# Two-layer graph network with segment softmax and segment sums over edges

A Trainium2 kernel in raw Bass, and a series of changes to it. Each change is traced through the code, then its result is given.

The kernel runs as a series of phases that project nodes, gather edge scores, normalise them with a segment softmax, sum messages per destination and finish each layer, with the large tensors handed between phases in DRAM. Within each batched phase, `staged` walks 98 batches of four 128-row tiles and gives each engine its stages at fixed lags, first unrolled, then in a `Fori` loop, then unrolled again. Buffers rotate over two or four slots chosen by `b.slot(n)`, and nearly every hand-over there is a semaphore count computed by `wait` from the batch index. `segment_sums` visits the tiles from last to first: a matmul with an equality matrix sums within each tile, a second one adds the row carried in `carry` through `brow`, and the result is scattered by index. A wait on a batch before the first one returns without waiting.

## The inputs

The reference program's inputs, by name, type and shape:

~~~text
x: float32 [50000, 128]
src: int32 [50000]
dst: int32 [50000]
edge_type_8: int32 [50000]
node_type_4: int32 [50000]
L0_gnn_W: float32 [128, 128]
L0_gnn_att_src: float32 [4, 32]
L0_gnn_att_dst: float32 [4, 32]
L0_gnn_bias: float32 [128]
L1_gnn_W_Q: float32 [4, 128, 128]
L1_gnn_W_K: float32 [4, 128, 128]
L1_gnn_W_V: float32 [4, 128, 128]
L1_gnn_W_edge: float32 [8, 128, 128]
L1_gnn_mu: float32 [8]
~~~

## The kernel

This version passes the check below. Parts that the changes do not touch are left out, as marked.

~~~python
from contextlib import ExitStack
import concourse.bass as bass
from concourse import mybir
P = 128
N = 50000
G = 4
NT = 392
NP = NT * P
NB = NT // G
U = 4
ROWS = G * P
K = 4
Q = NT // K
HEADS = 4
NTYPES = 4
ETYPES = 8
BIG = 1.0e30
SKIP = float(1 << 20)
F32 = mybir.dt.float32
I32 = mybir.dt.int32
U32 = mybir.dt.uint32
ALU = mybir.AluOpType
ACT = mybir.ActivationFunctionType
AX = mybir.AxisListType
# ... lines 25 to 27 left out
    def slot(self, n):
        return self.c % n
    def turn(self, n):
        return self.m * (U // n) + self.c // n
    def before(self, n):
        return Batch(self.m, self.c - n)
    def at(self, size, offset=0):
        return self.m * (U * size) + (self.c * size + offset)
def staged(eng, *stages):
    last_lag = max(lag for lag, _ in stages)
    first = -(-(U + last_lag) // U) * U
    turns = NB // U
    def step(n):
        for lag, work in stages:
            if 0 <= n - lag < NB:
                work(Batch((n - lag) // U, (n - lag) % U))
    for n in range(first):
        step(n)
    with eng.Fori(first // U, turns) as m:
        for r in range(U):
            for lag, work in stages:
                back = (r - lag) // U
                work(Batch(m + back if back else m, (r - lag) % U))
    for n in range(turns * U, NB + last_lag):
        step(n)
def wait(eng, sems, batch, per=1, part=None, apart=None):
    if isinstance(batch.m, int) and U * batch.m + batch.c < 0:
        return
    n = len(sems)
    eng.wait_ge(sems[batch.slot(n)], batch.turn(n) * per + (per if part is None else part))
    if apart is not None:
        eng.sem_inc(apart, 1)
# ... lines 60 to 75 left out
def layer_norm_scale(pool, b, mv, rstd, nmr, keep, mv_done, chain, nmr_done, turns):
# ... lines 77 to 80 left out
    pool.tensor_tensor(rstd[:, 1, :], rstd[:, 0, :], keep["power"][:, :], ALU.pow).then_inc(chain[0], 1)
    wait(pool, chain, b, 3, 3, apart=turns)
    pool.tensor_tensor(nmr[:, 1, :], nmr[:, 0, :], rstd[:, 1, :], ALU.mult).then_inc(nmr_done[0], 1)
def prepare(nc, sem, ident, d, keep):
    WX, WE, eps, power, sidx = keep["WX"], keep["WE"], keep["eps"], keep["power"], keep["sidx"]
    with ExitStack() as ctx:
        def sb(name, shape, dt=F32):
            return ctx.enter_context(nc.sbuf_tensor(name, shape, dt))
# ... lines 89 to 101 left out
        with nc.Block() as block:
            @block.sync
            def _(sp):
# ... lines 105 to 116 left out
                sp.wait_ge(brow_done, 1)
                sp.dma_start(d["brow"].rearrange("(k q) e -> q k e", k=K), brow[:, :, :]).then_inc(brow_st, 16)
                sp.wait_ge(brow_st, 16)
                sp.wait_ge(w_ld, 16 * 12)
            @block.gpsimd
            def _(pool):
                pool.memset(ones[:, :], 1.0).then_inc(ones_set, 1)
                pool.wait_ge(ones_set, 1)
                pool.affine_select(out=ident[:, :], in_=ones[:, :], compare_op=ALU.is_equal, fill=0.0,
                                   base=0, pattern=[[-1, P]], channel_multiplier=1).then_inc(id_set, 1)
                pool.memset(eps[:, :], 1e-5).then_inc(id_set, 1)
                pool.memset(power[:, :], -0.5).then_inc(id_set, 1)
                pool.wait_ge(id_set, 3)
            @block.vector
            def _(dve):
                dve.wait_ge(w_ld, 16 * 12)
                for i in range(2):
                    dve.tensor_tensor(prod[:, i, :], WX[:, 0:P], att[:, i, :], ALU.mult).then_inc(prod_done, 1)
                dve.wait_ge(prod_done, 2)
                dve.tensor_reduce(WX[:, P:P + 2 * HEADS], prod[:, :, :].rearrange("p i (h e) -> p (i h) e", h=HEADS),
                                  AX.X, ALU.add).then_inc(prep_done, 1)
                dve.tensor_scalar(mus[:, :], mus[:, :], float(P) ** -0.5, None, ALU.mult).then_inc(mus_done, 1)
                dve.wait_ge(mus_done, 1)
                for t in range(ETYPES):
                    dve.tensor_scalar(WE[:, t, :], wload[:, t, :], mus[:, t:t + 1], None, ALU.mult).then_inc(prep_done, 1)
                dve.tensor_tensor(same[:, :], dcol[:, :], dprev[:, :], ALU.is_equal).then_inc(same_done, 1)
                dve.wait_ge(same_done, 1)
                dve.scalar_tensor_tensor(out=sidx[:, :], in0=same[:, :], scalar=SKIP, in1=dcol[:, :],
                                         op0=ALU.mult, op1=ALU.add).then_inc(prep_done, 1)
                dve.tensor_tensor(brow[:, :, :], drow[:, :, 1:P + 1],
                                  drow[:, :, P + 1:P + 2].broadcast_to([Q, K, P]), ALU.is_equal).then_inc(brow_done, 1)
                dve.wait_ge(prep_done, ETYPES + 2)
def project_nodes(nc, one, ring, ident, d, keep):
    WX = keep["WX"]
    HA = P + HEADS
    with ExitStack() as ctx:
        def sb(n, name, shape, dt=F32):
            return [ctx.enter_context(nc.sbuf_tensor(f"n0_{name}{s}", shape, dt)) for s in range(n)]
# ... lines 155 to 158 left out
        psT = [ctx.enter_context(nc.psum_tensor(f"n0_psT{s}", [P, ROWS], F32)) for s in range(2)]
        psH = [ctx.enter_context(nc.psum_tensor(f"n0_psH{s}", [P, G, 256], F32)) for s in range(2)]
        x_ld, rows_st, drows_st = ring("n0_x_ld", 4), ring("n0_rows_st", 4), ring("n0_drows_st", 4)
        stat_done, mv_done, chain, nmr_done = one("n0_stat"), one("n0_mv"), one("n0_chain"), one("n0_nmr")
        h_done, t_done, hT_done, mm_done = one("n0_h"), one("n0_t"), one("n0_hT"), one("n0_mm")
        rows_done, ad_done, drows_done, turns = one("n0_rows"), one("n0_ad"), one("n0_drows"), one("n0_turns")[0]
        with nc.Block() as block:
            @block.sync
            def _(sp):
                def load(b):
                    wait(sp, h_done, b.before(4), G)
                    sp.dma_start(flat(x[b.slot(4)]), rows_of(d["x"], b.at(ROWS))).then_inc(x_ld[b.slot(4)], 16)
                def store(b):
                    wait(sp, rows_done, b)
                    sp.dma_start(parts_of(d["HA"], b.at(ROWS)), rows[b.slot(4)][:, :, 0:HA]).then_inc(rows_st[b.slot(4)], 16)
                def store_scores(b):
                    wait(sp, drows_done, b)
                    sp.dma_start(rows_of(d["D0"], b.at(ROWS)), flat(drows[b.slot(4)])).then_inc(drows_st[b.slot(4)], 16)
                staged(sp, (0, load), (3, store), (5, store_scores))
                all_landed(sp, rows_st, 16)
                all_landed(sp, drows_st, 16)
            @block.vector
            def _(dve):
                def moments(b):
                    wait(dve, x_ld, b, 16, apart=turns)
                    wait(dve, nmr_done, b.before(4), apart=turns)
                    layer_norm_stats(dve, b, x[b.slot(4)], stats[b.slot(4)], mv[b.slot(4)], stat_done, mv_done, turns)
                def turned(b):
                    wait(dve, t_done, b)
                    wait(dve, mm_done, b.before(2))
                    dve.tensor_copy(hT[b.slot(2)][:, :], psT[b.slot(2)][:, :]).then_inc(hT_done[0], 1)
                def self_scores(b):
# ... lines 191 to 193 left out
                    dve.tensor_copy(dr[:, :, 0:HEADS], r[:, :, HA:HA + HEADS]).then_inc(ad_done[0], 1)
                    dve.tensor_tensor(a[:, :, :], r[:, :, P:HA], r[:, :, HA:HA + HEADS], ALU.add).then_inc(ad_done[0], 1)
                    wait(dve, ad_done, b, 2)
                    dve.scalar_tensor_tensor(out=dr[:, :, HEADS:2 * HEADS], in0=a[:, :, :], scalar=0.2,
                                             in1=a[:, :, :], op0=ALU.mult, op1=ALU.max).then_inc(drows_done[0], 1)
                staged(dve, (0, moments), (2, turned), (4, self_scores))
            @block.gpsimd
            def _(pool):
                def scale(b):
                    wait(pool, h_done, b.before(4), G, apart=turns)
                    layer_norm_scale(pool, b, mv[b.slot(4)], rstd[b.slot(4)], nmr[b.slot(4)], keep, mv_done, chain,
                                     nmr_done, turns)
                staged(pool, (0, scale))
            @block.scalar
            def _(act):
                def normalise(b):
                    wait(act, nmr_done, b)
                    wait(act, t_done, b.before(2))
                    for g in range(G):
                        act.activation(h[b.slot(2)][:, g, :], x[b.slot(4)][:, g, :], ACT.Relu,
                                       bias=nmr[b.slot(4)][:, 1, g:g + 1],
                                       scale=rstd[b.slot(4)][:, 1, g:g + 1]).then_inc(h_done[0], 1)
                def products(b):
                    wait(act, mm_done, b)
                    wait(act, rows_st, b.before(4), 16)
                    wait(act, drows_done, b.before(4))
                    act.activation(rows[b.slot(4)][:, :, :], psH[b.slot(2)][:, :, 0:HA + HEADS],
                                   ACT.Copy).then_inc(rows_done[0], 1)
                staged(act, (0, normalise), (2, products))
            @block.tensor
            def _(pe):
                def turn(b):
                    wait(pe, hT_done, b.before(2))
                    for g in range(G):
                        wait(pe, h_done, b, G, g + 1)
                        mm = pe.transpose(psT[b.slot(2)][:, g * P:(g + 1) * P], h[b.slot(2)][:, g, :], ident[:, :])
                    mm.then_inc(t_done[0], 1)
                def project(b):
                    wait(pe, hT_done, b)
                    wait(pe, rows_done, b.before(2))
                    for g in range(G):
                        mm = pe.matmul(psH[b.slot(2)][:, g, 0:P + 2 * HEADS], hT[b.slot(2)][:, g * P:(g + 1) * P],
                                       WX[:, :], start=True, stop=True)
                    mm.then_inc(mm_done[0], 1)
                staged(pe, (0, turn), (1, project))
def gather_scores_0(nc, one, ring, d, keep):
    SC, SE = keep["SC"], keep["SE"]
    HA = P + HEADS
    with ExitStack() as ctx:
        def sb(n, name, shape, dt=F32):
            return [ctx.enter_context(nc.sbuf_tensor(f"a0_{name}{s}", shape, dt)) for s in range(n)]
# ... lines 245 to 250 left out
        with nc.Block() as block:
            @block.sync
            def _(sp):
                def load(b):
                    wait(sp, gathered, b.before(4), 16 * 2 * G)
                    sp.dma_start(idx[b.slot(4)][:, :], rows_of(d["edge_idx"], b.at(P), P, 1)).then_inc(idx_ld[b.slot(4)], 16)
                staged(sp, (0, load))
            @block.scalar
            def _(act):
                act.wait_ge(zero_set, 1)
                def store(b):
                    act.dma_start(rows_of(d["T0"], b.at(ROWS)), zero[:, :]).then_inc(zeros_st[b.slot(4)], 16)
                    act.dma_start(rows_of(d["T1"], b.at(ROWS)), zero[:, 0:G * (P + 1)]).then_inc(zeros_st[b.slot(4)], 16)
                    wait(act, gathered, b, 16 * 2 * G)
                    act.dma_start(parts_of(d["M"], b.at(ROWS)), srow[b.slot(4)][:, :, 0:P]).then_inc(msg_st[b.slot(4)], 16)
                staged(act, (0, store))
                all_landed(act, msg_st, 16)
                all_landed(act, zeros_st, 32)
            @block.gpsimd
            def _(pool):
                def gather(b):
                    i = idx[b.slot(4)]
                    wait(pool, idx_ld, b, 16, apart=turns)
                    wait(pool, msg_st, b.before(4), 16, apart=turns)
                    wait(pool, sc_done, b.before(4), 2, apart=turns)
                    for g in range(G):
                        pool.indirect_dma_start(srow[b.slot(4)][:, g, :], None, d["HA"][:, :], bass.IndirectOffsetOnAxis(
                            ap=i[:, g:g + 1], axis=0)).then_inc(gathered[b.slot(4)], 16)
                        pool.indirect_dma_start(drow[b.slot(4)][:, g, :], None, d["D0"][:, :], bass.IndirectOffsetOnAxis(
                            ap=i[:, G + g:G + g + 1], axis=0)).then_inc(gathered[b.slot(4)], 16)
                staged(pool, (0, gather))
            @block.vector
            def _(dve):
                dve.memset(zero[:, :], 0.0).then_inc(zero_set, 1)
                def score(b):
                    sr, dr, r = srow[b.slot(4)], drow[b.slot(4)], raw[b.slot(2)]
                    tiles = bass.ds(b.at(G), G)
                    wait(dve, gathered, b, 16 * 2 * G)
                    dve.tensor_tensor(r[:, :, :], sr[:, :, P:HA], dr[:, :, 0:HEADS], ALU.add).then_inc(raw_done[0], 1)
                    dve.tensor_copy(SE[:, :, tiles].rearrange("p h g -> p g h"),
                                    dr[:, :, HEADS:2 * HEADS]).then_inc(sc_done[0], 1)
                    wait(dve, raw_done, b)
                    dve.scalar_tensor_tensor(out=SC[:, :, tiles].rearrange("p h g -> p g h"), in0=r[:, :, :],
                                             scalar=0.2, in1=r[:, :, :], op0=ALU.mult,
                                             op1=ALU.max).then_inc(sc_done[0], 1)
                staged(dve, (0, score))
def segment_softmax(nc, sem, ident, d, H, SC, SE, least, tag):
    with ExitStack() as ctx:
        def sb(name, shape, dt=F32):
            return ctx.enter_context(nc.sbuf_tensor(f"{tag}_{name}", shape, dt))
# ... lines 301 to 310 left out
        ps = [ctx.enter_context(nc.psum_tensor(f"{tag}_ps{i}", [P, 512], F32)) for i in range(8)]
        names = ("ld", "flag", "far", "mx", "turned", "row", "scan", "end_t", "end", "carry", "in_t", "in", "scan2",
                 "max", "least", "back", "sub", "exp")
        S = {n: sem(f"{tag}_{n}") for n in names}
        with nc.Block() as block:
            @block.sync
            def _(sp):
                sp.dma_start(drow[:, :, :], d["dst_rows"].rearrange("(k q) e -> q k e", k=K)).then_inc(S["ld"], 16)
                for i in range(2):
                    sp.dma_start(ends[:, i, :], d["dst_ends"][i:i + 1, :].broadcast_to([H, NT + 1])).then_inc(S["ld"], 16)
                sp.wait_ge(S["ld"], 48)
            @block.vector
            def _(dve):
# ... lines 324 to 326 left out
                for i in range(2):
                    dve.tensor_tensor(far[:, i, :, :], drow[:, :, 1:P + 1], drow[:, :, 2 * i:2 * i + P],
                                      ALU.not_equal).then_inc(S["flag"], 1)
                    dve.tensor_tensor(tile_far[:, i, :], ends[:, i, 1:NT + 1], ends[:, i, 0:NT],
                                      ALU.not_equal).then_inc(S["flag"], 1)
                dve.memset(carry[:, 0, 0:1], -BIG).then_inc(S["flag"], 1)
                dve.memset(carry[:, 1, NT:NT + 1], -BIG).then_inc(S["flag"], 1)
                dve.wait_ge(S["flag"], 6)
                dve.tensor_scalar(far[:, :, :, :], far[:, :, :, :], -BIG, None, ALU.mult).then_inc(S["far"], 1)
                dve.tensor_scalar(tile_far[:, :, :], tile_far[:, :, :], -BIG, None, ALU.mult).then_inc(S["far"], 1)
                dve.wait_ge(S["far"], 2)
                def scans(k, h, start):
# ... lines 339 to 343 left out
                for k in range(K):
                    dve.wait_ge(S["row"], k + 1)
                    for h in range(H):
                        for ins in scans(k, h, (-BIG, -BIG)):
                            ins.then_inc(S["scan"], 1)
                dve.wait_ge(S["end"], 2)
                dve.tensor_tensor_scan(carry[:, 0, 1:NT + 1], tile_far[:, 0, :], tile_end[:, 0, :], -BIG, op0=ALU.add,
                                       op1=ALU.max).then_inc(S["carry"], 1)
                dve.tensor_tensor_scan(carry[:, 1, 0:NT][:, ::-1], tile_far[:, 1, ::-1], tile_end[:, 1, ::-1], -BIG,
                                       op0=ALU.add, op1=ALU.max).then_inc(S["carry"], 1)
                dve.wait_ge(S["in"], 1)
                for k in range(K):
# ... lines 356 to 359 left out
                dve.wait_ge(S["scan2"], 2 * K * H)
                dve.tensor_tensor(row[:, :, :, :], scan[0][:, :, :, :], scan[1][:, :, :, :], ALU.max).then_inc(S["max"], 1)
                if least is not None:
                    dve.wait_ge(S["max"], 1)
                    dve.tensor_scalar(row[:, :, :, :], row[:, :, :, :], least, None, ALU.max).then_inc(S["least"], 1)
                dve.wait_ge(S["back"], 1)
                for h in range(H):
                    dve.tensor_tensor(SC[:, h, :], SC[:, h, :], ps[h][:, 0:NT], ALU.subtract).then_inc(S["sub"], 1)
                    if SE is not None:
                        dve.tensor_tensor(SE[:, h, :], SE[:, h, :], ps[h][:, 0:NT], ALU.subtract).then_inc(S["sub"], 1)
            @block.tensor
            def _(pe):
# ... lines 372 to 378 left out
                for i in range(2):
# ... lines 380 to 382 left out
                    mm.then_inc(S["end_t"], 1)
                pe.wait_ge(S["carry"], 2)
                for i in range(2):
                    for k in range(K):
                        mm = pe.transpose(ps[6][0:Q, (i * K + k) * H:(i * K + k + 1) * H],
                                          carry[:, i, k * Q + i:(k + 1) * Q + i], ident[0:H, 0:H])
                mm.then_inc(S["in_t"], 1)
                pe.wait_ge(S["max"] if least is None else S["least"], 1)
                for h in range(H):
                    for k in range(K):
# ... lines 393 to 395 left out
            def _(act):
                for k in range(K):
                    act.wait_ge(S["turned"], k + 1)
                    act.activation(row[:, k, :, :].rearrange("q h e -> q (h e)"), ps[k][0:Q, 0:H * P],
                                   ACT.Copy).then_inc(S["row"], 1)
                for i in range(2):
                    act.wait_ge(S["end_t"], i + 1)
                    act.activation(tile_end[:, i, :], ps[4 + i][0:H, 0:NT], ACT.Copy).then_inc(S["end"], 1)
                act.wait_ge(S["in_t"], 1)
                act.activation(carry_in[:, :, :].rearrange("q i c -> q (i c)"), ps[6][0:Q, 0:2 * K * H],
                               ACT.Copy).then_inc(S["in"], 1)
                n = H * (2 if SE is not None else 1)
                act.wait_ge(S["sub"], n)
                act.activation(SC[:, :, :], SC[:, :, :], ACT.Exp).then_inc(S["exp"], 1)
                if SE is not None:
                    act.activation(SE[:, :, :], SE[:, :, :], ACT.Exp).then_inc(S["exp"], 1)
                act.wait_ge(S["exp"], 2 if SE is not None else 1)
def segment_sums(nc, one, ring, d, keep, H, EX, WS, table, tag):
    W = P + H
    WT = W + (H if WS is not None else 0)
    C = P // H
    outs = G + (1 if WS is not None else 0)
    with ExitStack() as ctx:
        def sb(n, name, shape, dt=F32):
            return [ctx.enter_context(nc.sbuf_tensor(f"{tag}_{name}{s}", shape, dt)) for s in range(n)]
        m, drow, brow = sb(4, "m", [P, G, P]), sb(4, "drow", [P, G, P], I32), sb(4, "brow", [1, ROWS])
        adj, msg, carry = sb(2, "adj", [P, G, P]), sb(2, "msg", [P, G, W]), sb(4, "carry", [1, G, W])
        out, idx, dcol = sb(4, "out", [P, G, WT]), sb(4, "idx", [P, G], U32), sb(1, "dcol", [P, NT], I32)[0]
        ps = [[ctx.enter_context(nc.psum_tensor(f"{tag}_ps{s}{g}", [P, 512], F32)) for g in range(G)] for s in range(2)]
        ld, scat = ring(f"{tag}_ld", 4), ring(f"{tag}_scat", 4)
        msg_done, adj_done, idx_done, own_done = one(f"{tag}_msg"), one(f"{tag}_adj"), one(f"{tag}_idx"), one(f"{tag}_own")
        sum_done, carry_done, out_done = one(f"{tag}_sum"), one(f"{tag}_carry"), one(f"{tag}_out")
        dcol_ld, zero_set, turns = one(f"{tag}_dcol_ld")[0], one(f"{tag}_zero")[0], one(f"{tag}_turns")[0]
        LAST = NT - G
        with nc.Block() as block:
            @block.sync
            def _(sp):
                sp.dma_start(dcol[:, :], d["dst_cols"][0, :, :]).then_inc(dcol_ld, 16)
                def load(b):
                    s, row0 = b.slot(4), b.at(-ROWS, LAST * P)
                    wait(sp, msg_done, b.before(4), 2, apart=turns)
                    wait(sp, adj_done, b.before(4), apart=turns)
                    wait(sp, sum_done, b.before(4), G, apart=turns)
                    sp.dma_start(flat(m[s]), rows_of(d["M"], row0)).then_inc(ld[s], 16)
                    sp.dma_start(flat(drow[s]), d["dst_flat"][0:1, bass.ds(row0, ROWS)].broadcast_to([P, ROWS])).then_inc(ld[s], 16)
                    sp.dma_start(brow[s][:, :], d["brow_flat"][0:1, bass.ds(row0, ROWS)]).then_inc(ld[s], 16)
                staged(sp, (0, load))
            @block.vector
            def _(dve):
                dve.memset(carry[3][:, 0, :], 0.0).then_inc(zero_set, 1)
                dve.wait_ge(dcol_ld, 16)
                def weigh(b):
                    tiles = bass.ds(b.at(-G, LAST), G)
                    loaded, ad, ms = m[b.slot(4)], adj[b.slot(2)], msg[b.slot(2)]
                    wait(dve, ld, b, 48)
                    wait(dve, own_done, b.before(2))
                    dve.tensor_tensor(ad[:, :, :], drow[b.slot(4)][:, :, :],
                                      dcol[:, tiles].unsqueeze(2).broadcast_to([P, G, P]), ALU.is_equal).then_inc(adj_done[0], 1)
                    ex = EX[:, :, tiles].rearrange("p h g -> p g h")
                    if H > 1:
                        dve.tensor_tensor(ms[:, :, 0:P].rearrange("p g (h c) -> p g h c", h=H),
                                          loaded[:, :, :].rearrange("p g (h c) -> p g h c", h=H),
                                          ex.unsqueeze(3).broadcast_to([P, G, H, C]), ALU.mult).then_inc(msg_done[0], 1)
                    else:
                        dve.tensor_tensor(ms[:, :, 0:P], loaded[:, :, :], ex.broadcast_to([P, G, P]),
                                          ALU.mult).then_inc(msg_done[0], 1)
                    dve.tensor_copy(ms[:, :, P:W], ex).then_inc(msg_done[0], 1)
                    wait(dve, scat, b.before(4), 16 * G)
                    dve.tensor_copy(idx[b.slot(4)][:, :], keep["sidx"][:, tiles]).then_inc(idx_done[0], 1)
                def hand_on(b):
                    wait(dve, own_done, b, apart=turns)
                    wait(dve, ld, b, 48, apart=turns)
                    wait(dve, sum_done, b.before(3), G, apart=turns)
                    for g in reversed(range(G)):
                        incoming = carry[b.slot(4)][:, g + 1, :] if g < G - 1 else carry[b.before(1).slot(4)][:, 0, :]
                        if g < G - 1:
                            wait(dve, carry_done, b, G, G - 1 - g)
                        else:
                            wait(dve, carry_done, b.before(1), G)
                        dve.scalar_tensor_tensor(out=carry[b.slot(4)][:, g, :], in0=incoming,
                                                 scalar=brow[b.slot(4)][:, g * P:g * P + 1],
                                                 in1=ps[b.slot(2)][g][0:1, 0:W], op0=ALU.mult,
                                                 op1=ALU.add).then_inc(carry_done[0], 1)
                staged(dve, (0, weigh), (1, hand_on))
            @block.tensor
            def _(pe):
                pe.wait_ge(zero_set, 1)
                def own(b):
                    wait(pe, msg_done, b, 2)
                    wait(pe, adj_done, b)
                    wait(pe, out_done, b.before(2), outs)
                    for g in reversed(range(G)):
                        mm = pe.matmul(ps[b.slot(2)][g][:, 0:W], adj[b.slot(2)][:, g, :], msg[b.slot(2)][:, g, :],
                                       start=True, stop=True)
                    mm.then_inc(own_done[0], 1)
                def behind(b):
                    wait(pe, carry_done, b, G)
                    for g in reversed(range(G)):
                        row = carry[b.slot(4)][:, g + 1, :] if g < G - 1 else carry[b.before(1).slot(4)][:, 0, :]
                        pe.matmul(ps[b.slot(2)][g][:, 0:W], brow[b.slot(4)][:, g * P:(g + 1) * P], row, start=False,
                                  stop=True, skip_group_check=True).then_inc(sum_done[0], 1)
                staged(pe, (0, own), (1, behind))
            @block.scalar
            def _(act):
                def take(b):
                    o = out[b.slot(4)]
                    wait(act, scat, b.before(4), 16 * G)
                    if WS is not None:
                        act.activation(o[:, :, W:WT], WS[:, :, bass.ds(b.at(-G, LAST), G)].rearrange("p h g -> p g h"),
                                       ACT.Copy).then_inc(out_done[0], 1)
                    for g in reversed(range(G)):
                        wait(act, sum_done, b, G, G - g)
                        act.activation(o[:, g, 0:W], ps[b.slot(2)][g][:, 0:W], ACT.Copy).then_inc(out_done[0], 1)
                staged(act, (0, take))
            @block.gpsimd
            def _(pool):
                def scatter(b):
                    wait(pool, idx_done, b, apart=turns)
                    wait(pool, out_done, b, outs, apart=turns)
                    for g in reversed(range(G)):
                        pool.indirect_dma_start(table[:, :], bass.IndirectOffsetOnAxis(ap=idx[b.slot(4)][:, g:g + 1], axis=0),
                                                out[b.slot(4)][:, g, :], None, bounds_check=NP - 1,
                                                oob_is_err=False).then_inc(scat[b.slot(4)], 16)
                staged(pool, (0, scatter))
                all_landed(pool, scat, 16 * G)
def finish_0_project_1(nc, one, ring, ident, d, keep):
    HA = P + HEADS
    WT = P + 2 * HEADS
    C = P // HEADS
    with ExitStack() as ctx:
        def sb(n, name, shape, dt=F32):
            return [ctx.enter_context(nc.sbuf_tensor(f"n1_{name}{s}", shape, dt)) for s in range(n)]
        x, ha, t0, nt = sb(4, "x", [P, G, P]), sb(4, "ha", [P, G, HA]), sb(4, "t0", [P, G, WT]), sb(4, "nt", [P, ROWS], I32)
        tot, w, dn, r = (sb(2, n, [P, G, HEADS]) for n in ("tot", "w", "dn", "r"))
        u, e, x1, h = sb(2, "u", [P, G, P]), sb(2, "e", [P, G, P]), sb(4, "x1", [P, G, P]), sb(2, "h", [P, G, P])
        stats, mv = sb(4, "stats", [P, G, 6]), sb(4, "mv", [P, G, 2])
        rstd, nmr = sb(4, "rstd", [P, 2, G]), sb(4, "nmr", [P, 2, G])
        hTm, qkv = sb(2, "hTm", [P, NTYPES, ROWS]), sb(4, "qkv", [P, G, 3 * P])
        psT = [ctx.enter_context(nc.psum_tensor(f"n1_psT{s}", [P, ROWS], F32)) for s in range(2)]
        psQ = [ctx.enter_context(nc.psum_tensor(f"n1_psQ{g}", [P, 512], F32)) for g in range(G)]
        ld, x1_st, qkv_st = ring("n1_ld", 4), ring("n1_x1_st", 4), ring("n1_qkv_st", 4)
        small, wide, exp_done, e_done, x1_done = one("n1_small"), one("n1_wide"), one("n1_exp"), one("n1_e"), one("n1_x1")
        stat_done, mv_done, chain, nmr_done = one("n1_stat"), one("n1_mv"), one("n1_chain"), one("n1_nmr")
        h_done, t_done, hT_done, mm_done = one("n1_h"), one("n1_t"), one("n1_hT"), one("n1_mm")
        xu_done, qkv_done, turns = one("n1_xu"), one("n1_qkv"), one("n1_turns")[0]
        WIDE = 4
        with nc.Block() as block:
            @block.sync
            def _(sp):
                def load(b):
                    row0, s = b.at(ROWS), b.slot(4)
                    wait(sp, x1_done, b.before(4), apart=turns)
                    wait(sp, hT_done, b.before(4), NTYPES, apart=turns)
                    sp.dma_start(flat(x[s]), rows_of(d["x"], row0)).then_inc(ld[s], 16)
                    sp.dma_start(flat(ha[s]), rows_of(d["HA"], row0)).then_inc(ld[s], 16)
                    sp.dma_start(flat(t0[s]), rows_of(d["T0"], row0)).then_inc(ld[s], 16)
                    sp.dma_start(nt[s][:, :], d["nt_flat"][0:1, bass.ds(row0, ROWS)].broadcast_to([P, ROWS])).then_inc(ld[s], 16)
                def store_x1(b):
                    wait(sp, x1_done, b)
                    sp.dma_start(rows_of(d["X1"], b.at(ROWS)), flat(x1[b.slot(4)])).then_inc(x1_st[b.slot(4)], 16)
                def store_qkv(b):
                    wait(sp, qkv_done, b, G)
                    sp.dma_start(parts_of(d["QT"], b.at(ROWS)), qkv[b.slot(4)][:, :, 0:P]).then_inc(qkv_st[b.slot(4)], 16)
                    sp.dma_start(parts_of(d["KV"], b.at(ROWS)), qkv[b.slot(4)][:, :, P:3 * P]).then_inc(qkv_st[b.slot(4)], 16)
# ... lines 560 to 563 left out
            def _(dve):
# ... lines 565 to 568 left out
                def combine(b):
                    t, two = t0[b.slot(4)], b.slot(2)
                    den, ws = t[:, :, P:HA], t[:, :, HA:WT]
                    uu = u[two][:, :, :]
                    wait(dve, ld, b, 64)
                    dve.tensor_tensor(tot[two][:, :, :], den, ws, ALU.add).then_inc(small[0], 1)
                    wait(dve, small, b, 4, 1)
                    dve.scalar_tensor_tensor(out=w[two][:, :, :], in0=tot[two][:, :, :], scalar=0.0, in1=ws,
                                             op0=ALU.is_equal, op1=ALU.add).then_inc(small[0], 1)
                    wait(dve, small, b, 4, 2)
                    dve.scalar_tensor_tensor(out=dn[two][:, :, :], in0=w[two][:, :, :], scalar=1e-16, in1=den,
                                             op0=ALU.add, op1=ALU.add).then_inc(small[0], 1)
                    dve.tensor_tensor(heads(uu), heads(ha[b.slot(4)][:, :, 0:P]), spread(w[two]), ALU.mult).then_inc(wide[0], 1)
                    wait(dve, small, b, 4, 3)
                    dve.reciprocal(r[two][:, :, :], dn[two][:, :, :]).then_inc(small[0], 1)
                    wait(dve, wide, b, WIDE, 1)
                    dve.tensor_tensor(uu, uu, t[:, :, 0:P], ALU.add).then_inc(wide[0], 1)
                    wait(dve, wide, b, WIDE, 2)
                    wait(dve, small, b, 4, 4)
                    dve.tensor_tensor(heads(uu), heads(uu), spread(r[two]), ALU.mult).then_inc(wide[0], 1)
                    wait(dve, wide, b, WIDE, 3)
                    dve.tensor_tensor(uu, uu, keep["bias"][:, :].unsqueeze(1).broadcast_to([P, G, P]),
                                      ALU.add).then_inc(wide[0], 1)
                def residual(b):
                    two, four = b.slot(2), b.slot(4)
                    wait(dve, wide, b, WIDE, 4)
                    wait(dve, exp_done, b)
                    dve.tensor_scalar(e[two][:, :, :], e[two][:, :, :], 1.0, -1.0, ALU.min, ALU.add).then_inc(e_done[0], 1)
                    dve.scalar_tensor_tensor(out=u[two][:, :, :], in0=u[two][:, :, :], scalar=0.0, in1=x[four][:, :, :],
                                             op0=ALU.max, op1=ALU.add).then_inc(xu_done[0], 1)
                    wait(dve, xu_done, b)
                    wait(dve, e_done, b)
                    wait(dve, x1_st, b.before(4), 16)
                    wait(dve, h_done, b.before(4), G)
                    dve.tensor_tensor(x1[four][:, :, :], u[two][:, :, :], e[two][:, :, :], ALU.add).then_inc(x1_done[0], 1)
                    wait(dve, x1_done, b, apart=turns)
                    layer_norm_stats(dve, b, x1[four], stats[four], mv[four], stat_done, mv_done, turns)
                def by_type(b):
                    wait(dve, t_done, b)
                    wait(dve, mm_done, b.before(2), G)
                    for t in range(NTYPES):
                        dve.scalar_tensor_tensor(out=hTm[b.slot(2)][:, t, :], in0=nt[b.slot(4)][:, :], scalar=float(t),
                                                 in1=psT[b.slot(2)][:, :], op0=ALU.is_equal,
                                                 op1=ALU.mult).then_inc(hT_done[0], 1)
                staged(dve, (0, combine), (1, residual), (2, by_type))
            @block.gpsimd
            def _(pool):
                def scale(b):
                    wait(pool, h_done, b.before(4), G, apart=turns)
                    layer_norm_scale(pool, b, mv[b.slot(4)], rstd[b.slot(4)], nmr[b.slot(4)], keep, mv_done, chain,
                                     nmr_done, turns)
                staged(pool, (0, scale))
            @block.scalar
            def _(act):
                def exponential(b):
                    wait(act, wide, b, WIDE, 4)
                    wait(act, x1_done, b.before(2))
                    act.activation(e[b.slot(2)][:, :, :], u[b.slot(2)][:, :, :], ACT.Exp).then_inc(exp_done[0], 1)
# ... lines 627 to 633 left out
                def products(b):
                    wait(act, qkv_st, b.before(4), 32)
                    for g in range(G):
                        wait(act, mm_done, b, G, g + 1)
                        act.activation(qkv[b.slot(4)][:, g, :], psQ[g][:, 0:3 * P], ACT.Copy).then_inc(qkv_done[0], 1)
                staged(act, (0, exponential), (1, normalise), (3, products))
            @block.tensor
            def _(pe):
                def turn(b):
                    wait(pe, hT_done, b.before(2), NTYPES)
                    for g in range(G):
                        wait(pe, h_done, b, G, g + 1)
                        mm = pe.transpose(psT[b.slot(2)][:, g * P:(g + 1) * P], h[b.slot(2)][:, g, :], ident[:, :])
                    mm.then_inc(t_done[0], 1)
                def project(b):
                    wait(pe, hT_done, b, NTYPES)
                    for g in range(G):
                        wait(pe, qkv_done, b.before(1), G, g + 1)
                        for t in range(NTYPES):
                            mm = pe.matmul(psQ[g][:, 0:3 * P], hTm[b.slot(2)][:, t, g * P:(g + 1) * P], keep["WN"][:, t, :],
                                           start=(t == 0), stop=(t == NTYPES - 1))
                        mm.then_inc(mm_done[0], 1)
                staged(pe, (0, turn), (1, project))
def gather_scores_1(nc, one, ring, ident, d, keep):
    SC = keep["SC1"]
    with ExitStack() as ctx:
        def sb(n, name, shape, dt=F32):
            return [ctx.enter_context(nc.sbuf_tensor(f"a1_{name}{s}", shape, dt)) for s in range(n)]
# ... lines 662 to 664 left out
        psT = [ctx.enter_context(nc.psum_tensor(f"a1_psT{s}", [P, ROWS], F32)) for s in range(2)]
        psK = [ctx.enter_context(nc.psum_tensor(f"a1_psK{s}", [P, G, P], F32)) for s in range(2)]
# ... lines 667 to 669 left out
        with nc.Block() as block:
            @block.sync
            def _(sp):
                def load(b):
                    wait(sp, gathered, b.before(4), 16 * 2 * G)
                    sp.dma_start(idx[b.slot(4)][:, :], rows_of(d["edge_idx"], b.at(P), P, 1)).then_inc(idx_ld[b.slot(4)], 16)
                    wait(sp, kT_done, b.before(4), ETYPES)
                    sp.dma_start(et[b.slot(4)][:, :], d["et_flat"][0:1, bass.ds(b.at(ROWS), ROWS)].broadcast_to(
                        [P, ROWS])).then_inc(et_ld[b.slot(4)], 16)
                staged(sp, (0, load))
            @block.scalar
            def _(act):
                def store(b):
                    wait(act, gathered, b, 16 * 2 * G)
                    act.dma_start(parts_of(d["M"], b.at(ROWS)), kv[b.slot(4)][:, :, P:2 * P]).then_inc(v_st[b.slot(4)], 16)
                staged(act, (0, store))
                all_landed(act, v_st, 16)
            @block.gpsimd
            def _(pool):
                def gather(b):
                    i = idx[b.slot(4)]
                    wait(pool, idx_ld, b, 16, apart=turns)
                    wait(pool, v_st, b.before(4), 16, apart=turns)
                    wait(pool, t_done, b.before(4), apart=turns)
                    wait(pool, prod_done, b.before(4), apart=turns)
                    for g in range(G):
                        pool.indirect_dma_start(kv[b.slot(4)][:, g, :], None, d["KV"][:, :], bass.IndirectOffsetOnAxis(
                            ap=i[:, g:g + 1], axis=0)).then_inc(gathered[b.slot(4)], 16)
                        pool.indirect_dma_start(q[b.slot(4)][:, g, :], None, d["QT"][:, :], bass.IndirectOffsetOnAxis(
                            ap=i[:, G + g:G + g + 1], axis=0)).then_inc(gathered[b.slot(4)], 16)
                staged(pool, (0, gather))
# ... lines 701 to 736 left out
def finish_1(nc, one, ring, d):
    with ExitStack() as ctx:
        def sb(n, name, shape, dt=F32):
            return [ctx.enter_context(nc.sbuf_tensor(f"n2_{name}{s}", shape, dt)) for s in range(n)]
# ... lines 741 to 746 left out
            def _(sp):
                def load(b):
                    wait(sp, o_done, b.before(4))
                    sp.dma_start(flat(x1[b.slot(4)]), rows_of(d["X1"], b.at(ROWS))).then_inc(ld[b.slot(4)], 16)
                    sp.dma_start(flat(t1[b.slot(4)]), rows_of(d["T1"], b.at(ROWS))).then_inc(ld[b.slot(4)], 16)
                staged(sp, (0, load))
            @block.vector
            def _(dve):
                def divide(b):
                    two, t = b.slot(2), t1[b.slot(4)]
                    wait(dve, ld, b, 32)
                    dve.tensor_scalar(dn[two][:, :, :], t[:, :, P:P + 1], 1e-10, None, ALU.add).then_inc(dn_done[0], 1)
                    wait(dve, dn_done, b)
                    dve.reciprocal(r[two][:, :, :], dn[two][:, :, :]).then_inc(r_done[0], 1)
                    wait(dve, r_done, b)
                    dve.tensor_tensor(u[two][:, :, :], t[:, :, 0:P], r[two][:, :, :].broadcast_to([P, G, P]),
                                      ALU.mult).then_inc(u_done[0], 1)
                    wait(dve, u_done, b)
                    wait(dve, o_st, b.before(4), 16)
                    dve.tensor_tensor(o[b.slot(4)][:, :, :], u[two][:, :, :], x1[b.slot(4)][:, :, :],
                                      ALU.add).then_inc(o_done[0], 1)
                staged(dve, (0, divide))
            @block.scalar
            def _(act):
                def store(b):
                    wait(act, o_done, b)
                    act.dma_start(rows_of(d["out"], b.at(ROWS)), flat(o[b.slot(4)])).then_inc(o_st[b.slot(4)], 16)
                staged(act, (0, store))
                all_landed(act, o_st, 16)
def gnn(nc, d):
    for name, shape in (("HA", (NP, P + HEADS)), ("D0", (NP, 2 * HEADS)), ("M", (NP, P)), ("T0", (NP, P + 2 * HEADS)),
                        ("T1", (NP, P + 1)), ("X1", (NP, P)), ("QT", (NP, P)), ("KV", (NP, 2 * P)), ("brow", (NT, P))):
        d[name] = nc.dram_tensor(f"scratch_{name}", shape, F32, kind="Internal").ap()
    d["brow_flat"] = d["brow"].rearrange("(o t) e -> o (t e)", o=1)
    with ExitStack() as ctx:
        def sb(name, shape, dt=F32):
            return ctx.enter_context(nc.sbuf_tensor(name, shape, dt))
        held = []
        def sem(name):
            held.append(nc.alloc_semaphore(name=name))
            return held[-1]
        def one(name):
            return [sem(name)]
# ... lines 790 to 822 left out
def kernel(x, src, dst, edge_type_8, node_type_4, L0_gnn_W, L0_gnn_att_src, L0_gnn_att_dst, L0_gnn_bias,
# ... lines 824 to 851 left out
    for name, a in arrays.items():
# ... lines 853 to 855 left out
        d[name] = nc.dram_tensor(f"in_{name}", a.shape, dt, kind="ExternalInput").ap()
    d["out"] = nc.dram_tensor("out_0", (NP, P), F32, kind="ExternalOutput").ap()
# ... lines 858 to 861 left out
~~~

## The check

Each version is built for the chip and then run in the instruction-level simulator with its race detector on. The run must end, and the outputs must be finite and agree with the reference within bounds. A version can fail by a data race (a PSUM bank conflict among them), a semaphore race, a deadlock, NaN or inf, wrong values, a read of memory that it has not written, or a refusal by the build. The simulator fills memory that was never written with NaN and refuses most reads of bytes that still belong to an earlier tile.

## Change 1, to the kernel above

~~~diff
--- before.py
+++ after.py
@@ -419,7 +419,7 @@
         def sb(n, name, shape, dt=F32):
             return [ctx.enter_context(nc.sbuf_tensor(f"{tag}_{name}{s}", shape, dt)) for s in range(n)]
         m, drow, brow = sb(4, "m", [P, G, P]), sb(4, "drow", [P, G, P], I32), sb(4, "brow", [1, ROWS])
-        adj, msg, carry = sb(2, "adj", [P, G, P]), sb(2, "msg", [P, G, W]), sb(4, "carry", [1, G, W])
+        adj, msg, carry = sb(2, "adj", [P, G, P]), sb(2, "msg", [P, G, W]), sb(2, "carry", [1, G, W])
         out, idx, dcol = sb(4, "out", [P, G, WT]), sb(4, "idx", [P, G], U32), sb(1, "dcol", [P, NT], I32)[0]
         ps = [[ctx.enter_context(nc.psum_tensor(f"{tag}_ps{s}{g}", [P, 512], F32)) for g in range(G)] for s in range(2)]
         ld, scat = ring(f"{tag}_ld", 4), ring(f"{tag}_scat", 4)
@@ -442,7 +442,7 @@
                 staged(sp, (0, load))
             @block.vector
             def _(dve):
-                dve.memset(carry[3][:, 0, :], 0.0).then_inc(zero_set, 1)
+                dve.memset(carry[1][:, 0, :], 0.0).then_inc(zero_set, 1)
                 dve.wait_ge(dcol_ld, 16)
                 def weigh(b):
                     tiles = bass.ds(b.at(-G, LAST), G)
@@ -462,21 +462,7 @@
                     dve.tensor_copy(ms[:, :, P:W], ex).then_inc(msg_done[0], 1)
                     wait(dve, scat, b.before(4), 16 * G)
                     dve.tensor_copy(idx[b.slot(4)][:, :], keep["sidx"][:, tiles]).then_inc(idx_done[0], 1)
-                def hand_on(b):
-                    wait(dve, own_done, b, apart=turns)
-                    wait(dve, ld, b, 48, apart=turns)
-                    wait(dve, sum_done, b.before(3), G, apart=turns)
-                    for g in reversed(range(G)):
-                        incoming = carry[b.slot(4)][:, g + 1, :] if g < G - 1 else carry[b.before(1).slot(4)][:, 0, :]
-                        if g < G - 1:
-                            wait(dve, carry_done, b, G, G - 1 - g)
-                        else:
-                            wait(dve, carry_done, b.before(1), G)
-                        dve.scalar_tensor_tensor(out=carry[b.slot(4)][:, g, :], in0=incoming,
-                                                 scalar=brow[b.slot(4)][:, g * P:g * P + 1],
-                                                 in1=ps[b.slot(2)][g][0:1, 0:W], op0=ALU.mult,
-                                                 op1=ALU.add).then_inc(carry_done[0], 1)
-                staged(dve, (0, weigh), (1, hand_on))
+                staged(dve, (0, weigh))
             @block.tensor
             def _(pe):
                 pe.wait_ge(zero_set, 1)
@@ -486,14 +472,18 @@
                     wait(pe, out_done, b.before(2), outs)
                     for g in reversed(range(G)):
                         mm = pe.matmul(ps[b.slot(2)][g][:, 0:W], adj[b.slot(2)][:, g, :], msg[b.slot(2)][:, g, :],
-                                       start=True, stop=True)
+                                       start=True, stop=False)
                     mm.then_inc(own_done[0], 1)
                 def behind(b):
-                    wait(pe, carry_done, b, G)
                     for g in reversed(range(G)):
-                        row = carry[b.slot(4)][:, g + 1, :] if g < G - 1 else carry[b.before(1).slot(4)][:, 0, :]
+                        if g < G - 1:
+                            wait(pe, carry_done, b, G, G - 1 - g)
+                            row = carry[b.slot(2)][:, g + 1, :]
+                        else:
+                            wait(pe, carry_done, b.before(1), G)
+                            row = carry[b.before(1).slot(2)][:, 0, :]
                         pe.matmul(ps[b.slot(2)][g][:, 0:W], brow[b.slot(4)][:, g * P:(g + 1) * P], row, start=False,
-                                  stop=True, skip_group_check=True).then_inc(sum_done[0], 1)
+                                  stop=True).then_inc(sum_done[0], 1)
                 staged(pe, (0, own), (1, behind))
             @block.scalar
             def _(act):
@@ -505,6 +495,7 @@
                                        ACT.Copy).then_inc(out_done[0], 1)
                     for g in reversed(range(G)):
                         wait(act, sum_done, b, G, G - g)
+                        act.activation(carry[b.slot(2)][:, g, :], ps[b.slot(2)][g][0:1, 0:W], ACT.Copy).then_inc(carry_done[0], 1)
                         act.activation(o[:, g, 0:W], ps[b.slot(2)][g][:, 0:W], ACT.Copy).then_inc(out_done[0], 1)
                 staged(act, (0, take))
             @block.gpsimd
~~~

The change moves the carry chain of `segment_sums` from `hand_on` on the vector engine to a copy in `take` of row 0 of the finished `ps`, and cuts `carry` to two buffers. Two things are to be checked: whether `behind` and `take` can always satisfy each other's waits on `carry_done` and `sum_done`, and whether each `carry` and `ps` buffer is rewritten only after its last read.

`behind` runs g from 3 to 0. In batch n its g = 3 waits for `carry_done` 4n, supplied by the four copies of batch n-1; for n = 0 `wait` returns at once and the row is `carry[1]` row 0, zeroed before `pe.wait_ge(zero_set, 1)` passes. That matmul raises `sum_done` to 4n+1, which `take` needs at g = 3; its copy raises `carry_done` to 4n+1, which `behind` needs at g = 2, and so down to g = 0. `own` of batch n+1 stands ahead of `behind` of batch n but needs `out_done` only of batch n-1. Every wait is reachable.

`take` of batch n first writes `carry[b.slot(2)]` after `sum_done` 4n+1. That count includes every `behind` matmul of batches n-2 and n-1, the only readers of the old rows.

Each `ps[s][g]` is one 2 KiB bank. `own` restarts it after all `out_done` of batch n-2. The row 0 copy stands just ahead of the `o` copy, and the Trainium skill's PSUM page makes ScalarE's queue strict FIFO, so both reads precede the restart.

Verdict: it passes the check.

Result: the version passed the check.

## Change 2, on top of change 1

~~~diff
--- before.py
+++ after.py
@@ -171,10 +171,9 @@
                 def store(b):
                     wait(sp, rows_done, b)
                     sp.dma_start(parts_of(d["HA"], b.at(ROWS)), rows[b.slot(4)][:, :, 0:HA]).then_inc(rows_st[b.slot(4)], 16)
-                def store_scores(b):
                     wait(sp, drows_done, b)
                     sp.dma_start(rows_of(d["D0"], b.at(ROWS)), flat(drows[b.slot(4)])).then_inc(drows_st[b.slot(4)], 16)
-                staged(sp, (0, load), (3, store), (5, store_scores))
+                staged(sp, (0, load), (3, store))
                 all_landed(sp, rows_st, 16)
                 all_landed(sp, drows_st, 16)
             @block.vector
~~~

The change folds `store_scores` of `project_nodes` into `store`, so both stores of a batch are issued at lag 3 on the sync queue. Two things are to be checked: whether `drows_done` for a batch can be reached with only the `load` calls issued before that wait, and whether `drows` and `rows` buffers are refilled only after their stores have read them.

On the sync queue step n issues `load` of batch n and then `store` of batch n-3. `store` of batch 0 therefore comes at step 3, when loads 0 to 3 have been issued, and it now holds `wait(sp, drows_done, b)` for a count of 1. `drows_done` is raised by `self_scores`, which the vector engine runs at lag 4. In its step 4 the order is `moments` of batch 4, `turned` of batch 2, `self_scores` of batch 0.

`moments` of batch 4 begins with `wait(dve, x_ld, b, 16, apart=turns)`: slot 0, turn 1, a count of 32. Load 0 gave that semaphore 16, and the next 16 come from load 4, at step 4 of the sync queue, behind the blocked `store`. The sync queue waits for the vector engine and the vector engine for the sync queue, so the kernel stops.

No buffer is refilled too early here. `products` waits for `rows_st` of batch b-4, and slot 0 of `drows` is next filled by `self_scores` of batch 4, at vector step 8, which is never reached.

Verdict: it deadlocks.

Result: the version deadlocked.

~~~text
DeadlockException: Deadlock detected!
simulate(): machine quiescent with 5 timeline(s) still parked — deadlock:
  Core 0: DVE waits for SP, SP waits for DVE.
  The program has branches, so an instruction said to be still to come may never run.
  Core 0: DVE is stuck at I-380 (EventSemaphore, just before kernel.py:72): n0_x_ld_0 (Sem100) is 16 and must be >= 32. SP I-137 (DMACopy, kernel.py:170) would add 16, but comes 1 instruction after I-135, where SP is stuck; 2 more instructions would add to it.
  Core 0: SP is stuck at I-135 (DMACopy, kernel.py:175): n0_drows (Sem122) is 0 and must be >= 1. DVE I-400 (TensorScalarPtr, kernel.py:196) would add 1, but comes 15 instructions after I-380, where DVE is stuck; 13 more instructions would add to it.
[cut]
~~~

## Change 3, on top of change 1

~~~diff
--- before.py
+++ after.py
@@ -528,8 +528,8 @@
         small, wide, exp_done, e_done, x1_done = one("n1_small"), one("n1_wide"), one("n1_exp"), one("n1_e"), one("n1_x1")
         stat_done, mv_done, chain, nmr_done = one("n1_stat"), one("n1_mv"), one("n1_chain"), one("n1_nmr")
         h_done, t_done, hT_done, mm_done = one("n1_h"), one("n1_t"), one("n1_hT"), one("n1_mm")
-        xu_done, qkv_done, turns = one("n1_xu"), one("n1_qkv"), one("n1_turns")[0]
-        WIDE = 4
+        qkv_done, turns = one("n1_qkv"), one("n1_turns")[0]
+        WIDE = 5
         with nc.Block() as block:
             @block.sync
             def _(sp):
@@ -586,8 +586,8 @@
                     wait(dve, exp_done, b)
                     dve.tensor_scalar(e[two][:, :, :], e[two][:, :, :], 1.0, -1.0, ALU.min, ALU.add).then_inc(e_done[0], 1)
                     dve.scalar_tensor_tensor(out=u[two][:, :, :], in0=u[two][:, :, :], scalar=0.0, in1=x[four][:, :, :],
-                                             op0=ALU.max, op1=ALU.add).then_inc(xu_done[0], 1)
-                    wait(dve, xu_done, b)
+                                             op0=ALU.max, op1=ALU.add).then_inc(wide[0], 1)
+                    wait(dve, wide, b, WIDE)
                     wait(dve, e_done, b)
                     wait(dve, x1_st, b.before(4), 16)
                     wait(dve, h_done, b.before(4), G)
~~~

The change drops `xu_done` in `finish_0_project_1`, has the update of `u` in `residual` increment `wide`, and raises `WIDE` to 5. Two things are to be checked: whether each wait on `wide` in `combine` is reachable given the order in which `combine` and `residual` increment it, and whether the `wide` count awaited in `exponential` means that batch's `u` is ready.

The vector engine runs `staged(dve, (0, combine), (1, residual), (2, by_type))`, so step 1 issues `combine` of batch 1 before `residual` of batch 0. `combine` increments `wide` four times, and `residual` now adds the fifth. After `combine` of batch 0 the count is 4. In batch 1 the product into `heads(uu)` makes it 5, and then `wait(dve, wide, b, WIDE, 1)` asks for 1*5 + 1 = 6. The missing increment belongs to `residual` of batch 0, which stands behind this wait on the same engine, so the vector engine blocks itself.

`exponential` of batch 0 asks for 4, which is that batch's finished `u`. For batch 1 it asks for 9, the count stays at 5, and the scalar engine stops as well; `x1_done` is never raised.

There is a second fault behind this one. `residual` of batch 0 waits for `wide` 5 before adding `u` and `e`, a count that `combine` of batch 1 already supplies, so the wait would not cover the update of `u`. The blocked `combine` is met first.

Verdict: it deadlocks.

Result: the version deadlocked.

~~~text
DeadlockException: Deadlock detected!
simulate(): machine quiescent with 46 timeline(s) still parked — deadlock:
  core 0 I-3331: parked on SemWait { wait: SyncWait { sync_type: semaphore, id: 116, ant_name: Some("n1_x1"), wait_mode: sem_ge_imm, wait_value: Some(1), wait_reg: None }, receive_overhead_ns: 0 }
  core 0 I-3689: parked on SemWait { wait: SyncWait { sync_type: semaphore, id: 113, ant_name: Some("n1_wide"), wait_mode: sem_ge_imm, wait_value: Some(6), wait_reg: None }, receive_overhead_ns: 7 }
  core 0 I-3691: parked on DeviceAcquire { device: Engine { engine: DVE, component: WAIT_STAGE }, role: OTHER, parts: DeviceParts { mask: 65535, mode: 0 } }
[cut]
~~~
